# A change to a kernel

A Trainium2 kernel in raw Bass. Each change is traced through the code before it is run; then its result is given, and at the end why.

## The inputs

From the reference program:

~~~python
kernel_name = 'mk_prb_d1_jaxref_r4_c44b06'
~~~

The reference program's inputs, by name, type and shape:

~~~text
L0_attn_x: float32 [2, 2048, 256]
L0_attn_W_Q: float32 [16, 64, 256]
L0_attn_b_Q: float32 [16, 64]
L0_attn_W_K: float32 [16, 64, 256]
L0_attn_b_K: float32 [16, 64]
L0_attn_W_V: float32 [16, 64, 256]
L0_attn_b_V: float32 [16, 64]
L0_attn_W_O: float32 [16, 256, 64]
L0_attn_b_O: float32 [256]
L0_ffn_router_weight: float32 [32, 256]
L0_ffn_e_score_correction_bias: float32 [32]
L0_ffn_gate_up_proj: float32 [32, 256, 256]
L0_ffn_down_proj: float32 [32, 256, 128]
L0_ffn_shared_gate: float32 [512, 256]
L0_ffn_shared_up: float32 [512, 256]
L0_ffn_shared_down: float32 [256, 512]
~~~

## The kernel

This version passes the check below. Parts that the changes do not touch are left out, as marked.

~~~python
from contextlib import ExitStack
import concourse.bass as bass
from concourse import mybir
F32 = mybir.dt.float32
F32R = mybir.dt.float32r
BF16 = mybir.dt.bfloat16
U32 = mybir.dt.uint32
ALU = mybir.AluOpType
ACT = mybir.ActivationFunctionType
AX = mybir.AxisListType
P = 128
B, T, D = 2, 2048, 256
TOK = B * T
NT = TOK // P
DK = D // P
H, DH = 16, 64
E, K = 32, 8
I, SI = 128, 512
CAP = 512
LIMIT, SCALE, EPS = 7.0, 2.5, 1e-5
CH = 512
NC = TOK // CH
TPC = CH // P
NS = T // P
SLOTS = E * CAP
def wait_pos(eng, sem, value):
    if not isinstance(value, int) or value > 0:
        eng.wait_ge(sem, value)
def wait_apart(eng, sem, value, passed):
    if isinstance(value, int):
        wait_pos(eng, sem, value)
    else:
        eng.wait_ge(sem, value)
        eng.sem_inc(passed, 1)
class Memory:
    def __init__(self, nc, stack, tag):
        self.nc, self.stack, self.tag = nc, stack, tag
    def sb(self, name, shape, dt=F32):
        return self.stack.enter_context(self.nc.sbuf_tensor(f"{self.tag}_{name}", shape, dt))
    def ps(self, name, shape, dt=F32):
        return self.stack.enter_context(self.nc.psum_tensor(f"{self.tag}_{name}", shape, dt))
    def sem(self, name):
        return self.stack.enter_context(self.nc.semaphore(f"{self.tag}_{name}"))
    def sems(self, name, n):
        return [self.sem(f"{name}{i}") for i in range(n)]
def project_and_route(nc, io, scr, keep, ahead):
    with ExitStack() as stack:
        m = Memory(nc, stack, "pr")
        ps = m.ps("ps", [P, 8, CH])
        x_sb = m.sb("x", [P, NT, D])
        xn = m.sb("xn", [P, NT, D])
        xnT = m.sb("xnT", [P, DK, TOK])
        wq = m.sb("wq", [P, DK, H * DH])
        wk = m.sb("wk", [P, DK, H * DH])
        wv = m.sb("wv", [P, DK, H * DH])
        wg = m.sb("wg", [P, DK, SI])
        wu = m.sb("wu", [P, DK, SI])
        wd = m.sb("wd", [P, SI // P, D])
        wr = m.sb("wr", [P, DK, E])
        bq = m.sb("bq", [P, H // 2])
        bk = m.sb("bk", [P, H // 2])
        bv = m.sb("bv", [P, H * DH])
        bo = m.sb("bo", [P, D])
        eb = m.sb("eb", [P, E])
        stats = m.sb("stats", [P, NT, 6])
        moments = m.sb("moments", [P, NT, 2])
        veps = m.sb("veps", [P, NT])
        minus_half = m.sb("minus_half", [P, NT])
        rstd = m.sb("rstd", [P, NT])
        score = m.sb("score", [P, NT, E])
        mask = m.sb("mask", [P, NT, E])
        weight = m.sb("weight", [P, NT, E])
        key = m.sb("key", [P, NT, E])
        ebase = m.sb("ebase", [P, NT, E])
        tables = m.sb("tables", [P, 2, NT, E])
        ta, tb = tables[:, 0, :, :], tables[:, 1, :, :]
        maskb = m.sb("maskb", [P, NT * E], BF16)
        top = m.sb("top", [P, NT, K])
        wsum = m.sb("wsum", [P, NT])
        spare = m.sb("spare", [P, 1])
        earlier = m.sb("earlier", [P, P], BF16)
        onesb = m.sb("onesb", [P, P], BF16)
        stage_i = m.sb("stage_i", [P, 2, K], U32)
        part_hi = m.sb("part_hi", [P, 4, CH], F32R)
        part_lo = m.sb("part_lo", [P, 4, CH], F32R)
        zeros = m.sb("zeros", [P, 1024])[:, :]
        v_rows = part_hi[:, :, :].bitcast(F32)
        silu_g = score[:, :, :].rearrange("p t e -> p (t e)").rearrange("p (u c) -> p u c", c=CH)
        hid = tables[:, :, :, :].rearrange("p a t e -> p (a t e)").rearrange("p (u c) -> p u c", c=CH)
        stage_x = ebase[:, 0:2 * D // E, :].rearrange("p t e -> p (t e)").rearrange("p (q d) -> p q d", d=D)
        qk_sums = ahead["xe"][:, :, 0:CH // D, :].rearrange("p q t d -> p q (t d)")
        score_T = qk_sums[0:E, :, :]
        base = key[:, :, :].rearrange("p t e -> p (t e)").rearrange("p (t d) -> p t d", d=D)
        x_loaded = m.sems("x_loaded", 4)
        wr_loaded = m.sem("wr_loaded")
        weights_loaded = m.sem("weights_loaded")
        zero_made = m.sem("zero_made")
        zero_stored = m.sem("zero_stored")
        consts_made = m.sem("consts_made")
        stats_done = m.sem("stats_done")
        moments_done = m.sem("moments_done")
        pool_step = m.sem("pool_step")
        rstd_done = m.sem("rstd_done")
        xn_done = m.sem("xn_done")
        xt_ready = m.sem("xt_ready")
        xnT_done = m.sem("xnT_done")
        logits_done = m.sem("logits_done")
        sigmoid_done = m.sem("sigmoid_done")
        scores_turned = m.sem("scores_turned")
        score_done = m.sem("score_done")
        mask_done = m.sem("mask_done")
        counts_done = m.sem("counts_done")
        counts_read = m.sem("counts_read")
        index_done = m.sem("index_done")
        route_step = m.sem("route_step")
        staged = m.sem("staged")
        scattered = m.sems("scattered", 2)
        qk_ready = m.sem("qk_ready")
        qk_hi = m.sem("qk_hi")
        qk_lo = m.sem("qk_lo")
        qk_sum = m.sem("qk_sum")
        qk_stored = m.sems("qk_stored", 4)
        v_ready = m.sem("v_ready")
        v_summed = m.sem("v_summed")
        v_stored = m.sems("v_stored", 4)
        gu_ready = m.sem("gu_ready")
        silu_done = m.sem("silu_done")
# ... lines 128 to 132 left out
        block = stack.enter_context(nc.Block())
        XG = NT // 4
        ZR = SLOTS // P // 4
        N_WEIGHTS = 11
        ROUTED = 3
        ZEROS_FIRST = 10
        COUNTS_AT = 7
        EXPERTS_AT = 24
        def qk_units(c):
            for u in range(H):
                yield c * H + u, u, u % 2, u // 2
        @block.sync
        def _(sp):
            sp.dma_start(wr[:, :, :], io["wr"]).then_inc(wr_loaded, 16)
            for g in range(4):
                sp.dma_start(x_sb[:, g * XG:(g + 1) * XG, :],
                             io["x"][g * XG * P:(g + 1) * XG * P, :].rearrange("(t p) d -> p t d", p=P)
                             ).then_inc(x_loaded[g], 16)
            for dst, src in ((wq, io["wq"]), (wk, io["wk"]), (wv, io["wv"]), (wg, io["wg"]),
                             (wu, io["wu"]), (wd, io["wd"])):
                sp.dma_start(dst[:, :, :], src).then_inc(weights_loaded, 16)
            sp.dma_start(bq[:, :], io["bq"]).then_inc(weights_loaded, 16)
            sp.dma_start(bk[:, :], io["bk"]).then_inc(weights_loaded, 16)
            sp.dma_start(bv[:, :], io["bv"].partition_broadcast(P)).then_inc(weights_loaded, 16)
            sp.dma_start(bo[:, :], io["bo"].partition_broadcast(P)).then_inc(weights_loaded, 16)
            sp.dma_start(eb[:, :], io["eb"].partition_broadcast(P)).then_inc(weights_loaded, 16)
            sp.wait_ge(zero_made, 1)
            def zero_rows(g):
                sp.dma_start(scr["xbuf"].rearrange("(g p r) d -> g p (r d)", p=P, r=4)[g], zeros
                             ).then_inc(zero_stored, 16)
            for g in range(ZEROS_FIRST):
                zero_rows(g)
            sp.dma_start(scr["ye"][SLOTS:SLOTS + P, :], zeros[:, 0:D]).then_inc(zero_stored, 16)
            def store_qk(c):
                for n, u, is_key, pair in qk_units(c):
                    dst = scr["k"].rearrange("(x a) t -> a x t", a=2) if is_key else scr["q"]
                    wait_apart(sp, qk_lo, n + 1, sp_waits)
                    for part, src in ((0, part_hi), (1, part_lo)):
                        sp.dma_start(dst[part, pair * P:(pair + 1) * P, bass.ds(c * CH, CH)],
                                     src[:, u % 4, :].bitcast(F32)).then_inc(qk_stored[u % 4], 16)
                    if isinstance(n, int) and n % 2 and ZEROS_FIRST + n // 2 < ZR:
                        zero_rows(ZEROS_FIRST + n // 2)
            for c in range(ROUTED):
                store_qk(c)
            with sp.Fori(0, NC) as c:
                wait_apart(sp, base_done, c + 1, sp_waits)
                sp.dma_start(scr["base"][:, bass.ds(c * TPC, TPC), :], base[:, :, :]).then_inc(base_stored, 16)
            with sp.Fori(ROUTED, NC) as c:
                store_qk(c)
            for t in range(NT):
                if t == EXPERTS_AT:
                    for q in range(2):
                        sp.wait_ge(scattered[q], NT // 2 * K * 16)
                    for e in range(2):
                        load_expert(sp, io, scr, ahead, e, e)
                for half in range(2):
                    n = 2 * t + half
                    wait_apart(sp, v_summed, n + 1, sp_waits)
                    sp.dma_start(scr["v"][half * 8:half * 8 + 8, :, t, :].rearrange("h p c -> p h c"),
                                 v_rows[:, n % 4, :].rearrange("p (h c) -> p h c", c=DH)
                                 ).then_inc(v_stored[n % 4], 16)
            for n in range(4):
                sp.wait_ge(qk_stored[n], NC * H // 4 * 32)
            for n in range(4):
                sp.wait_ge(v_stored[n], 2 * NT // 4 * 16)
            sp.wait_ge(base_stored, NC * 16)
            sp.wait_ge(zero_stored, (ZR + 1) * 16)
        @block.gpsimd
        def _(pool):
            ident = keep["ident"]
            nc.gpsimd.memset(ident[:, :], 0.0)
            nc.gpsimd.memset(earlier[:, :], 1.0)
            nc.gpsimd.memset(onesb[:, :], 1.0)
            nc.gpsimd.memset(minus_half[:, :], -0.5).then_inc(pool_step, 1)
            pool.wait_ge(pool_step, 1)
            nc.gpsimd.affine_select(out=ident[:, :], in_=ident[:, :], compare_op=ALU.not_equal, fill=1.0,
                                    base=0, pattern=[[-1, P]], channel_multiplier=1)
            nc.gpsimd.affine_select(out=earlier[:, :], in_=earlier[:, :], compare_op=ALU.is_gt, fill=0.0,
                                    base=0, pattern=[[1, P]], channel_multiplier=-1)
            nc.gpsimd.iota(spare[:, :], pattern=[[0, 1]], base=SLOTS + 1, channel_multiplier=1,
                           allow_small_or_imprecise_dtypes=True)
            nc.gpsimd.iota(ebase[:, :, :], pattern=[[0, NT], [CAP, E]], base=1, channel_multiplier=0,
                           allow_small_or_imprecise_dtypes=True).then_inc(consts_made, 1)
            for g in range(4):
                tiles = slice(g * XG, (g + 1) * XG)
                wait_apart(pool, moments_done, g + 1, pool_waits)
                nc.gpsimd.tensor_scalar(veps[:, tiles], moments[:, tiles, 1], EPS, None, ALU.add
                                        ).then_inc(pool_step, 1)
                wait_apart(pool, pool_step, g + 2, pool_waits)
                nc.gpsimd.tensor_tensor(rstd[:, tiles], veps[:, tiles], minus_half[:, tiles], ALU.pow
                                        ).then_inc(rstd_done, 1)
            for c in range(ROUTED):
                for n, u, is_key, pair in qk_units(c):
                    pool.wait_ge(qk_sum, n + 1)
                    nc.gpsimd.tensor_tensor(part_lo[:, u % 4, :], qk_sums[:, u % 2, :],
                                            part_hi[:, u % 4, :].bitcast(F32), ALU.subtract).then_inc(qk_lo, 1)
            pool.wait_ge(index_done, 1)
            pool.wait_ge(zero_stored, (ZR + 1) * 16)
            def scatter(i):
                for q in range(2):
                    wait_apart(pool, scattered[q], i * (K * 16), pool_waits)
                    nc.gpsimd.tensor_copy(stage_i[:, q, :], keep["index"][:, bass.ds(2 * i + q, 1), :]
                                          .rearrange("p a k -> p (a k)"))
                    nc.gpsimd.tensor_copy(stage_x[:, q, :], xn[:, bass.ds(2 * i + q, 1), :]
                                          .rearrange("p a d -> p (a d)")).then_inc(staged, 1)
                    wait_apart(pool, staged, 2 * i + q + 1, pool_waits)
                    for k in range(K):
                        nc.gpsimd.indirect_dma_start(
                            out=scr["xbuf"][:, :],
                            out_offset=bass.IndirectOffsetOnAxis(ap=stage_i[:, q, k:k + 1], axis=0),
                            in_=stage_x[:, q, :], in_offset=None,
                            bounds_check=SLOTS - 1, oob_is_err=False).then_inc(scattered[q], 16)
            scatter(0)
            with pool.Fori(1, NT // 2) as i:
                scatter(i)
            for q in range(2):
                pool.wait_ge(scattered[q], NT // 2 * K * 16)
        @block.scalar
        def _(act):
            def sigmoid(c):
                act.wait_ge(logits_done, c + 1)
                wait_pos(act, scores_turned, c - 1)
                nc.scalar.activation(score_T[:, c % 2, :], ps[0:E, 6 + c % 2, :], ACT.Sigmoid
                                     ).then_inc(sigmoid_done, 1)
            for c in range(NC):
                for n in (2 * c, 2 * c + 1):
                    act.wait_ge(xt_ready, n + 1)
                    nc.scalar.copy(xnT[:, n % 2, c * CH:(c + 1) * CH], ps[:, n % 4, :]).then_inc(xnT_done, 1)
                if c:
                    sigmoid(c - 1)
            sigmoid(NC - 1)
            for half in range(2):
                act.wait_ge(scores_turned, (half + 1) * NC // 2)
                nc.scalar.copy(score[:, half * 16:half * 16 + 16, :],
                               ps[:, 4 + half, :].rearrange("p (t e) -> p t e", e=E)).then_inc(score_done, 1)
            def qk_high(c):
                for n, u, is_key, pair in qk_units(c):
                    bias = (bk if is_key else bq)[:, pair:pair + 1]
                    act.wait_ge(qk_ready, n + 1)
                    wait_pos(act, qk_stored[u % 4], (c * 4 + u // 4) * 32)
                    nc.scalar.activation(part_hi[:, u % 4, :], ps[:, 4 + u % 4, :], ACT.Identity, bias=bias
                                         ).then_inc(qk_hi, 1)
                    if isinstance(c, int):
                        wait_pos(act, qk_lo, n - 1)
                        nc.scalar.activation(qk_sums[:, u % 2, :], ps[:, 4 + u % 4, :], ACT.Identity, bias=bias
                                             ).then_inc(qk_sum, 1)
            for c in range(ROUTED):
                qk_high(c)
            with act.Fori(0, NC) as c:
                for u in range(4):
                    act.wait_ge(gu_ready, c * 4 + u + 1)
                    nc.scalar.activation(silu_g[:, u % 2, :], ps[:, 2 * (u % 2), :], ACT.Silu
                                         ).then_inc(silu_done, 1)
            with act.Fori(ROUTED, NC) as c:
                qk_high(c)
        @block.vector
        def _(dve):
            nc.vector.memset(zeros, 0.0).then_inc(zero_made, 1)
            for g in range(4):
                tiles = range(g * XG, (g + 1) * XG)
# ... lines 293 to 302 left out
                for t in tiles:
                    last = nc.vector.tensor_scalar(xn[:, t, :], x_sb[:, t, :], moments[:, t, 0:1],
                                                   rstd[:, t:t + 1], ALU.subtract, ALU.mult)
                    if t % TPC == TPC - 1:
                        last.then_inc(xn_done, 1)
            steps = [0]
            def link(ins):
                steps[0] += 1
                ins.then_inc(route_step, 1)
                dve.wait_ge(route_step, steps[0])
            dve.wait_ge(xn_done, NC)
            dve.wait_ge(weights_loaded, N_WEIGHTS * 16)
            link(nc.vector.tensor_tensor(x_sb[:, :, :], x_sb[:, :, :],
                                         bo[:, :].unsqueeze(1).to_broadcast([P, NT, D]), ALU.add))
            dve.wait_ge(score_done, 2)
            link(nc.vector.tensor_tensor(key[:, :, :], score[:, :, :],
                                         eb[:, :].unsqueeze(1).to_broadcast([P, NT, E]), ALU.add))
            for t in range(NT):
                last = nc.vector.max(top[:, t, :], key[:, t, :])
            link(last)
            for t in range(NT):
                last = nc.vector.match_replace(ta[:, t, :], top[:, t, :], key[:, t, :], -3.0e38)
            link(last)
            nc.vector.tensor_tensor(maskb[:, :].rearrange("p (t e) -> p t e", e=E), ta[:, :, :], key[:, :, :],
                                    ALU.not_equal).then_inc(mask_done, 1)
            link(nc.vector.tensor_tensor(mask[:, :, :], ta[:, :, :], key[:, :, :], ALU.not_equal))
            link(nc.vector.tensor_tensor(weight[:, :, :], score[:, :, :], mask[:, :, :], ALU.mult))
            link(nc.vector.tensor_reduce(wsum[:, :], weight[:, :, :], AX.X, ALU.add))
            link(nc.vector.tensor_scalar(wsum[:, :], wsum[:, :], 1e-20, None, ALU.add))
            link(nc.vector.reciprocal(wsum[:, :], wsum[:, :]))
            link(nc.vector.tensor_tensor(weight[:, :, :], weight[:, :, :],
                                         wsum[:, :].unsqueeze(2).to_broadcast([P, NT, E]), ALU.mult))
            nc.vector.tensor_scalar(weight[:, :, :], weight[:, :, :], SCALE, None, ALU.mult)
            dve.wait_ge(counts_done, 1)
            counts = ps[:, 2:4, :].rearrange("p b (t e) -> p (b t) e", e=E)
            within = ps[:, 0:2, :].rearrange("p b (t e) -> p (b t) e", e=E)
            link(nc.vector.tensor_copy(ta[:, :, :], counts))
            a, b = ta, tb
            for s in (1, 2, 4, 8, 16):
                nc.vector.tensor_copy(b[:, 0:s, :], a[:, 0:s, :])
                link(nc.vector.tensor_tensor(b[:, s:NT, :], a[:, s:NT, :], a[:, 0:NT - s, :], ALU.add))
                a, b = b, a
            link(nc.vector.tensor_tensor(b[:, :, :], counts, a[:, :, :], ALU.subtract))
            nc.vector.tensor_tensor(a[:, :, :], within, b[:, :, :], ALU.subtract).then_inc(counts_read, 1)
            dve.wait_ge(counts_read, 1)
            link(nc.vector.scalar_tensor_tensor(out=b[:, :, :], in0=a[:, :, :], scalar=float(CAP),
                                                in1=mask[:, :, :], op0=ALU.is_lt, op1=ALU.mult))
            dve.wait_ge(consts_made, 1)
            link(nc.vector.tensor_tensor(a[:, :, :], a[:, :, :], ebase[:, :, :], ALU.add))
            link(nc.vector.tensor_tensor(key[:, :, :], a[:, :, :], b[:, :, :], ALU.mult))
            for t in range(NT):
                last = nc.vector.max(top[:, t, :], key[:, t, :])
            link(last)
            rows = ta[:, 0:K, :].rearrange("p k e -> p (k e)")
            flat = top[:, :, :].rearrange("p t k -> p (t k)")
            link(nc.vector.tensor_scalar(rows, flat, 0.0, spare[:, :], ALU.is_equal, ALU.mult))
            nc.vector.scalar_tensor_tensor(out=keep["index"][:, :, :].rearrange("p t k -> p (t k)"), in0=rows,
                                           scalar=-1.0, in1=flat, op0=ALU.add, op1=ALU.add
                                           ).then_inc(index_done, 1)
            dve.wait_ge(index_done, 1)
            for k in range(K):
                link(nc.vector.tensor_tensor(ta[:, :, :], key[:, :, :],
                                             top[:, :, k:k + 1].to_broadcast([P, NT, E]), ALU.is_equal))
                link(nc.vector.tensor_tensor(tb[:, :, :], ta[:, :, :], weight[:, :, :], ALU.mult))
                nc.vector.tensor_reduce(keep["gain"][:, :, k:k + 1], tb[:, :, :], AX.X, ALU.add)
            def shared(c):
                for u in range(4):
                    dve.wait_ge(silu_done, c * 4 + u + 1)
                    if u == 0:
                        wait_pos(dve, down_ready, c)
                    nc.vector.tensor_tensor(hid[:, u, :], silu_g[:, u % 2, :], ps[:, 2 * (u % 2) + 1, :],
                                            ALU.mult).then_inc(hid_done, 1)
                dve.wait_ge(down_ready, c + 1)
                wait_pos(dve, base_stored, c * 16)
                for h in range(2):
                    last = nc.vector.tensor_tensor(base[:, 2 * h:2 * h + 2, :],
                                                   ps[:, 4 + h, :].rearrange("p (t d) -> p t d", d=D),
                                                   x_sb[:, bass.ds(c * TPC + 2 * h, 2), :], ALU.add)
                last.then_inc(base_done, 1)
            shared(0)
            with dve.Fori(1, NC) as c:
                shared(c)
            dve.wait_ge(qk_lo, ROUTED * H)
            with dve.Fori(ROUTED, NC) as c:
# ... lines 387 to 400 left out
        def _(pe):
            def logits(c):
                pe.wait_ge(xnT_done, 2 * c + 2)
                wait_pos(pe, sigmoid_done, c - 1)
                for k in range(DK):
                    last = nc.tensor.matmul(ps[0:E, 6 + c % 2, :], wr[:, k, :], xnT[:, k, c * CH:(c + 1) * CH],
                                            start=(k == 0), stop=(k == DK - 1))
                last.then_inc(logits_done, 1)
            def turn_scores(c):
                pe.wait_ge(sigmoid_done, c + 1)
                for t in range(c * TPC, (c + 1) * TPC):
                    last = nc.tensor.transpose(ps[:, 4 + t // 16, (t % 16) * E:(t % 16 + 1) * E],
                                               score_T[:, c % 2, t % TPC * P:(t % TPC + 1) * P],
                                               keep["ident"][0:E, 0:E])
                last.then_inc(scores_turned, 1)
# ... lines 416 to 434 left out
            def counts():
                pe.wait_ge(mask_done, 1)
                for h in range(2):
                    nc.tensor.matmul(ps[:, h, :], earlier[:, :], maskb[:, h * 512:(h + 1) * 512],
                                     start=True, stop=True)
                    last = nc.tensor.matmul(ps[:, 2 + h, :], onesb[:, :], maskb[:, h * 512:(h + 1) * 512],
                                            start=True, stop=True)
                last.then_inc(counts_done, 1)
            pe.wait_ge(weights_loaded, N_WEIGHTS * 16)
# ... lines 444 to 480 left out
            pe.wait_ge(qk_lo, ROUTED * H)
            shared(0, True)
            with pe.Fori(1, NC - 1) as c:
                shared(c, True)
            shared(NC - 1, False)
            pe.wait_ge(base_done, NC)
            with pe.Fori(ROUTED, NC) as c:
                qk(c)
            for n in range(2 * NT):
# ... lines 490 to 495 left out
                last.then_inc(v_ready, 1)
def load_expert(sp, io, scr, ahead, e, q):
    sp.dma_start(ahead["xe"][:, q, :, :], scr["xbuf"][bass.ds(e * CAP, CAP), :]
                 .rearrange("(t p) d -> p t d", p=P)).then_inc(ahead["loaded"][q], 16)
    sp.dma_start(ahead["gu"][:, q, :, :], io["gu"][bass.ds(e, 1), :, :, :]
                 .rearrange("a p k o -> p (a k) o")).then_inc(ahead["loaded"][q], 16)
    sp.dma_start(ahead["dn"][:, q, :], io["dn"][bass.ds(e, 1), :, :]
                 .rearrange("a p d -> p (a d)")).then_inc(ahead["loaded"][q], 16)
def run_experts(nc, io, scr, keep, ahead, start):
    with ExitStack() as stack:
        m = Memory(nc, stack, "ex")
        ps = m.ps("ps", [P, 8, CH])
        CT = CAP // P
# ... lines 509 to 511 left out
        up = m.sb("up", [P, 2, CAP])
        silu_g = m.sb("silu_g", [P, 2, CAP])
        hid = m.sb("hid", [P, 2, CAP])
        dn_old = m.sb("dn_old", [P, 2, D])
        ye = start["acc"][:, TILES // 2:, :].rearrange("p (q t) d -> p q t d", q=2)
        stored = start["ye_stored"]
        turned = m.sem("turned")
# ... lines 519 to 530 left out
        def _(sp):
            def load(i):
                for q in range(2):
                    e = 2 * i + q
                    wait_apart(sp, turned, 2 * i + q - 1, sp_waits)
                    wait_apart(sp, gu_ready, 2 * i + q - 1, sp_waits)
                    wait_apart(sp, dn_kept, 2 * i + q - 1, sp_waits)
                    load_expert(sp, io, scr, ahead, e, q)
            for part in range(2):
                load_k(sp, scr, start, 0, 0, 0, part)
            load_q(sp, scr, start, 0, 0, 0)
            with sp.Fori(1, E // 2) as i:
                load(i)
        @block.gpsimd
        def _(pool):
            def store(i):
                for q in range(2):
                    e = 2 * i + q
                    wait_apart(pool, ye_done, 2 * i + q + 1, pool_waits)
                    pool.dma_start(scr["ye"][bass.ds(e * CAP, CAP), :].rearrange("(t p) d -> p t d", p=P),
                                   ye[:, q, :, :]).then_inc(stored[q], 16)
            with pool.Fori(0, E // 2) as i:
                store(i)
        @block.scalar
        def _(act):
            def turn(i, q):
                n = 2 * i + q
                act.wait_ge(turned, n + 1)
                nc.scalar.copy(xeT[:, q, :, :], ps[:, 0:2, :]).then_inc(xeT_done, 1)
            def down(i, q):
                n = 2 * i + q
                act.wait_ge(down_ready, n + 1)
                wait_pos(act, stored[q], i * 16)
                nc.scalar.copy(ye[:, q, :, :].rearrange("p t d -> p (t d)"),
                               ps[:, 2:4, :].rearrange("p b c -> p (b c)")).then_inc(ye_done, 1)
            def silu(i, q):
                n = 2 * i + q
                act.wait_ge(gate_done, n + 1)
                nc.scalar.activation(silu_g[:, q, :], gate[:, q, :], ACT.Silu).then_inc(silu_done, 1)
            for q in range(2):
                turn(0, q)
                silu(0, q)
            def both(i):
                for q in range(2):
                    turn(i, q)
                    down(i - 1, q)
                    silu(i, q)
            both(1)
            with act.Fori(2, E // 2) as i:
                both(i)
            for q in range(2):
                down(E // 2 - 1, q)
        @block.vector
        def _(dve):
            def hidden(i):
                for q in range(2):
                    n = 2 * i + q
                    dve.wait_ge(gu_ready, n + 1)
                    wait_pos(dve, down_ready, n - 1)
                    nc.vector.tensor_copy(dn_old[:, q, :], dn[:, q, :]).then_inc(dn_kept, 1)
                    nc.vector.tensor_scalar(gate[:, q, :], ps[:, 4 + 2 * q, :], LIMIT, None, ALU.min
                                            ).then_inc(gate_done, 1)
                    nc.vector.tensor_scalar(up[:, q, :], ps[:, 5 + 2 * q, :], LIMIT, -LIMIT, ALU.min, ALU.max
                                            ).then_inc(up_done, 1)
                    dve.wait_ge(up_done, n + 1)
                    dve.wait_ge(silu_done, n + 1)
                    nc.vector.tensor_tensor(hid[:, q, :], silu_g[:, q, :], up[:, q, :], ALU.mult
                                            ).then_inc(hid_done, 1)
            hidden(0)
            with dve.Fori(1, E // 2) as i:
                hidden(i)
        @block.tensor
        def _(pe):
            def turn(i, q):
                pe.wait_ge(loaded[q], i * 48 + 48)
                wait_pos(pe, xeT_done, 2 * i + q)
                for k in range(DK):
                    for t in range(CT):
                        last = nc.tensor.transpose(ps[:, k, t * P:(t + 1) * P],
                                                   xe[:, q, t, k * P:(k + 1) * P], keep["ident"][:, :])
                last.then_inc(turned, 1)
            def gate_up(i, q):
                n = 2 * i + q
                pe.wait_ge(xeT_done, n + 1)
                wait_pos(pe, up_done, n - 1)
                for side in range(2):
                    for k in range(DK):
                        last = nc.tensor.matmul(ps[:, 4 + 2 * q + side, :], gu[:, q, k, side * I:(side + 1) * I],
                                                xeT[:, q, k, :], start=(k == 0), stop=(k == DK - 1))
                last.then_inc(gu_ready, 1)
            def down(i, q):
                n = 2 * i + q
                pe.wait_ge(hid_done, n + 1)
                pe.wait_ge(dn_kept, n + 1)
                wait_pos(pe, ye_done, n)
                for t in range(CT):
                    last = nc.tensor.matmul(ps[:, 2 + t // 2, (t % 2) * D:(t % 2 + 1) * D],
                                            hid[:, q, t * P:(t + 1) * P], dn_old[:, q, :], start=True, stop=True)
                last.then_inc(down_ready, 1)
            for q in range(2):
                turn(0, q)
                gate_up(0, q)
            def both(i):
                for q in range(2):
                    turn(i, q)
                    down(i - 1, q)
                    gate_up(i, q)
            both(1)
            with pe.Fori(2, E // 2) as i:
                both(i)
            for q in range(2):
                down(E // 2 - 1, q)
GT = 4
TILES = T // P
GROUPS = TILES // GT
QD = P // 32
MOVED = 14
TURNED = NS - MOVED
PV_LAG = 2 * GT + 1
OUT_LAG = 3 * GT + 2
LAST = OUT_LAG + TILES
PV_PLACES = ((12, 16), (0, 4), (4, 8), (8, 12))
FETCHED = {2: (0, 2), 6: (2, 5), 10: (5, 8)}
SCALED = {6: (0, 2), 10: (2, 5), 14: (5, 8)}
ADDED = {8: (0, 2), 12: (2, 5), 15: (5, 8)}
RING = 4
FIRST_TILES = (14, 15, 13, 12)
ACROSS = (0, 2, 1, 3)
EARLY = ((0, 2), (4, 6))
LATE = (2, 4)
PV_BANK, TURN_BANK = 6, 7
def load_q(sp, scr, start, b, h, g):
    for part, dst in ((0, start["q_hh"]), (1, start["q_ll"])):
        src = scr["q"][part, bass.ds(h * DH, DH), b * T + g * CH:b * T + (g + 1) * CH]
        sp.dma_start(dst[:, g % 2, :].bitcast(F32), src.unsqueeze(1).to_broadcast([DH, 2, CH])
                     ).then_inc(start["q_loaded"][g % 2], 16)
def load_k(sp, scr, start, b, h, side, part):
    keys = slice(part * T // 2, (part + 1) * T // 2)
    sp.dma_start(start["k_hl"][:, side, keys].bitcast(F32),
                 scr["k"][bass.ds(h * P, P), b * T + part * T // 2:b * T + (part + 1) * T // 2]
                 ).then_inc(start["k_loaded"][side], 16)
def attend(nc, io, scr, keep, ahead, start):
    with ExitStack() as stack:
# ... lines 674 to 718 left out
        g_staged = m.sem("g_staged")
        gathered = m.sems("gathered", 3)
        g_scaled = m.sem("g_scaled")
        g_added = m.sem("g_added")
# ... lines 723 to 747 left out
        def over_heads(eng, body):
            for b in range(B):
                for s in slots(b, 0):
                    body(b, 0, s)
                with nc.Fori(0, H // 2 - 1, engines=[eng.engine], hint_back_edge=True,
                             head_slot={eng.engine: 0}) as i:
                    for u in (1, 2):
                        for s in slots(b, (i, u)):
                            body(b, (i, u), s)
                for s in slots(b, H - 1):
                    body(b, H - 1, s)
        def exchanges(head, g):
            return (head * (GROUPS // 2) + g // 2 + 1) * (QD * (QD - 1) * 16)
        @block.sync
        def _(sp):
            def next_q(b, h, g):
                group = (b * H + h) * GROUPS + g
                wait_apart(sp, late_scored, GT * (group - 1), sp_waits)
                load_q(sp, scr, start, b, h, g)
            def next_k(b, h, side, part):
                wait_apart(sp, late_scored, (b * H + h - 1) * TILES, sp_waits)
                load_k(sp, scr, start, b, h, side, part)
            def load_v(b, h, place):
                wait_apart(sp, pv_done, GT * ((b * H + h) * GROUPS - 1) + place + 1, sp_waits)
                first, end = PV_PLACES[place]
                sp.dma_start(v[:, first:end, :],
                             scr["v"][bass.ds(h, 1), :, b * NS + first:b * NS + end, :]
                             .rearrange("a p t c -> p (a t) c")).then_inc(v_loaded[place], 16)
            def load_wo(b, h, side):
                wait_apart(sp, projected, (b * H + h - 1) * TILES + 1, sp_waits)
                sp.dma_start(wo[:, side, :], io["wo"][bass.ds(h, 1), :, :].rearrange("a p d -> p (a d)")
                             ).then_inc(wo_loaded[side], 16)
# ... lines 780 to 788 left out
            def load_base(b, q):
                tiles = slice(q * GT, (q + 1) * GT)
                if b:
                    sp.wait_ge(first_stored[q], 16)
                elif q == GROUPS // 2:
                    for side in range(2):
                        sp.wait_ge(start["ye_stored"][side], E // 2 * 16)
                sp.dma_start(acc[:, tiles, :], scr["base"][:, b * TILES + q * GT:b * TILES + (q + 1) * GT, :]
                             ).then_inc(base_loaded[q], 16)
            def store_first(q):
                sp.wait_ge(added, (H - 1) * TILES + (q + 1) * GT)
                sp.dma_start(io["out"][q * GT * P:(q + 1) * GT * P, :].rearrange("(t p) d -> p t d", p=P),
                             acc[:, q * GT:(q + 1) * GT, :]).then_inc(first_stored[q], 16)
# ... lines 802 to 812 left out
            def store_out(b):
                for t in range(TILES):
                    sp.wait_ge(added, ((b + 1) * H - 1) * TILES + t + 1)
                    sp.dma_start(io["out"][(b * TILES + t) * P:(b * TILES + t + 1) * P, :], acc[:, t, :]
                                 ).then_inc(out_stored, 16)
# ... lines 818 to 843 left out
                        head_loads(b, 2 * i + u, u % 2, (b, 2 * i + u - 1), (b, 2 * i + u + 1))
                head_loads(b, H - 1, 1, (b, H - 2), (b + 1, 0) if b + 1 < B else None)
            exchange(B - 1, H - 1, GROUPS - 1)
            store_out(B - 1)
            sp.wait_ge(out_stored, TILES * 16)
            for q in range(GROUPS):
                sp.wait_ge(first_stored[q], 16)
        def row(k):
            return rows_first[:, k, :] if k < K // 2 else rows_last[:, k - K // 2, :]
        def wait_gathered(eng, n, slot, passed):
            first, end = FETCHED[slot]
            wait_apart(eng, gathered[slot // GT], n * (end - first) * 16 + (end - first) * 16, passed)
        @block.gpsimd
        def _(pool):
            def fetch(b, s):
                h, n = s["h"], s["head"]
                first, end = FETCHED[s["s"]]
                if first == 0:
                    tile = b * TILES + h
                    nc.gpsimd.tensor_copy(g_index[:, :], keep["index"][:, bass.ds(tile, 1), :]
                                          .rearrange("p a k -> p (a k)"))
                    nc.gpsimd.tensor_copy(g_gain[:, :], keep["gain"][:, bass.ds(tile, 1), :]
                                          .rearrange("p a k -> p (a k)")).then_inc(g_staged, 1)
                    wait_apart(pool, g_staged, n + 1, pool_waits)
                for k in range(first, end):
                    nc.gpsimd.indirect_dma_start(
                        out=row(k), out_offset=None, in_=scr["ye"][:, :],
                        in_offset=bass.IndirectOffsetOnAxis(ap=g_index[:, k:k + 1], axis=0),
                        bounds_check=SLOTS + P - 1, oob_is_err=True).then_inc(gathered[s["s"] // GT], 16)
            def routed(b, s):
                h, n = s["h"], s["head"]
                first, end = ADDED[s["s"]]
                into = acc[:, bass.ds(h, 1), :].rearrange("p a d -> p (a d)")
                for k in range(first, end):
                    wait_apart(pool, g_scaled, n * K + k + 1, pool_waits)
                    nc.gpsimd.tensor_tensor(into, into, row(k), ALU.add).then_inc(g_added, 1)
                    wait_apart(pool, g_added, n * K + k + 1, pool_waits)
            def diagonal(group, parity, half):
                wait_apart(pool, blocks_done, GT * (group + 1), pool_waits)
                wait_apart(pool, pv_done, GT * (group - 1), pool_waits)
                for r in (2 * half, 2 * half + 1):
                    nc.gpsimd.tensor_copy(moved[r * 32:(r + 1) * 32, parity, r, :, :, :],
                                          blocks[r * 32:(r + 1) * 32, parity, r, :, :, :]).then_inc(diag_done, 1)
                wait_apart(pool, diag_done, QD * group + 2 * half + 2, pool_waits)
            def body(b, h, s):
                i = s["s"]
                if i == 0 and isinstance(h, tuple) and h[1] == 1:
                    for q in range(GROUPS):
                        pool.wait_ge(base_loaded[q], 16 * (b + 1))
                if s["out"]:
                    group, g, j, behind = s["out"]
                    n, t = group * GT + j, g * GT + j
                    if h == 0 and not behind:
                        pool.wait_ge(base_loaded[t // GT], 16 * (b + 1))
                    wait_apart(pool, scaled, n + 1, pool_waits)
                    nc.gpsimd.tensor_tensor(acc[:, t, :], acc[:, t, :], scaled_sb[:, t % RING, :], ALU.add
                                            ).then_inc(added, 1)
                    wait_apart(pool, added, n + 1, pool_waits)
                if h == 0 and i in ADDED:
                    pool.wait_ge(base_loaded[0], 16 * (b + 1))
                if s["pv"] and s["pv"][2] == 0:
                    group, g, _ = s["pv"]
                    tiles = slice(g * GT, (g + 1) * GT)
                    wait_apart(pool, early_exp, GT * (group + 1), pool_waits)
                    nc.gpsimd.tensor_tensor(total[:, tiles], half_sum[:, tiles, 0], half_sum[:, tiles, 1], ALU.add
                                            ).then_inc(sum_step, 1)
                    wait_apart(pool, sum_step, group + 1, pool_waits)
# ... lines 911 to 922 left out
        def _(pe):
            def score(s, half):
# ... lines 925 to 936 left out
                for u, bank in enumerate(range(*banks)):
                    c = 2 * half + u
                    for q, first in ((q_hh, True), (q_ll, False)):
                        last = nc.tensor.matmul(ps[:, bank, :], q[:, g % 2, j * P:(j + 1) * P],
                                                k_hl[:, side, c * CH:(c + 1) * CH],
# ... lines 942 to 973 left out
            def project(s):
# ... lines 975 to 982 left out
                for side in (0, DH):
                    last = nc.tensor.matmul(ps[side:side + DH, TURN_BANK, 0:D],
                                            oT[:, g % 2, j * P + side:j * P + side + DH], wo[:, s["out_side"], :],
                                            start=True, stop=True)
                last.then_inc(projected, 1)
            def body(b, h, s):
                if s["late"]:
                    transpose(s)
                if s["scores"]:
                    score(s, 0)
                    score(s, 1)
                if s["out"]:
                    project(s)
                if s["pv"]:
                    times_v(s)
            over_heads(pe, body)
        @block.scalar
        def _(act):
            def take(s):
                group, parity, j = s["turn"]
                act.wait_ge(turned, s["tile"])
                wait_pos(act, pv_done, GT * (group - 2) + 1)
                nc.scalar.copy(turned_sb[:, parity, :, :, j, :],
                               ps[:, TURN_BANK, 0:TURNED * P].rearrange("p (t r c) -> p t r c", r=QD, c=32)).then_inc(copied, 1)
            def exponent(s, half):
                i, tile = s["s"], s["tile"]
                wait_pos(act, blocks_done, tile - 1)
                if half == 1:
                    act.wait_ge(max_done, tile + 1)
                    wait_pos(act, turned, tile - 1)
                    banks, done = LATE, late_exp
                else:
                    banks, done = EARLY[i % 2], early_exp
                nc.scalar.activation(prob[:, i % 2, half * 1024:(half + 1) * 1024],
                                     ps[:, banks[0]:banks[1], :].rearrange("p b c -> p (b c)"),
                                     ACT.Exp, bias=neg_max[:, i % 2:i % 2 + 1], scale=DH ** -0.5,
                                     accum_out=half_sum[:, i % TILES, half:half + 1]).then_inc(done, 1)
            def scale_out(s):
                group, g, j, _ = s["out"]
                n, t = group * GT + j, g * GT + j
                act.wait_ge(projected, n + 1)
                if j == 0:
                    act.wait_ge(inv_done, group + 1)
                wait_pos(act, added, n + 1 - (RING if s["s"] >= 2 else 2))
                nc.scalar.activation(scaled_sb[:, t % RING, :], ps[:, TURN_BANK, 0:D], ACT.Identity,
                                     scale=inv[:, t:t + 1]).then_inc(scaled, 1)
            def body(b, h, s):
                if s["out"]:
                    scale_out(s)
                if s["scores"]:
                    exponent(s, 1)
                if s["turn"]:
                    take(s)
                if s["scores"]:
                    exponent(s, 0)
                if s["pv"] and s["pv"][2] == GT - 1:
                    group, g, _ = s["pv"]
                    act.wait_ge(pv_done, GT * (group + 1))
                    wait_pos(act, projected, GT * (group - 1) + 1)
                    nc.scalar.copy(oT[:, g % 2, :].rearrange("p (j r c) -> p r j c", r=QD, c=32),
                                   ps[:, PV_BANK, :].rearrange("p (r j c) -> p r j c", j=GT, c=32)
                                   ).then_inc(oT_done, 1)
                if s["s"] in SCALED:
                    first, end = SCALED[s["s"]]
                    wait_gathered(act, s["head"], s["s"] - 4, act_waits)
                    for k in range(first, end):
                        nc.scalar.activation(row(k), row(k), ACT.Identity, scale=g_gain[:, k:k + 1]
                                             ).then_inc(g_scaled, 1)
            over_heads(act, body)
        @block.vector
        def _(dve):
            def maximum(s, half):
                i, tile = s["s"], s["tile"]
                dve.wait_ge(late_scored if half else early_scored, tile + 1)
                banks = LATE if half else EARLY[i % 2]
                nc.vector.tensor_reduce(half_max[:, i % 2, half:half + 1], ps[:, banks[0]:banks[1], :],
                                        AX.XY, ALU.max).then_inc(max_step, 1)
                if half == 1:
                    dve.wait_ge(max_step, 2 * tile + 2)
                    wait_pos(dve, early_exp, tile - 1)
                    nc.vector.tensor_scalar(neg_max[:, i % 2:i % 2 + 1], half_max[:, i % 2, 0:1],
                                            half_max[:, i % 2, 1:2], -(DH ** -0.5), ALU.max, ALU.mult
                                            ).then_inc(max_done, 1)
            def turn_blocks(s):
                group, parity, j = s["turn"]
                g = (s["s"] - 1) // GT % GROUPS
                back = 1 if s["s"] == 0 else 0
                dve.wait_ge(early_exp, s["tile"])
                if j == 0:
                    wait_pos(dve, exchanged[parity], exchanges(s["head"] - back, g) - QD * (QD - 1) * 16)
                    wait_pos(dve, diag_done, QD * (group - 1))
                nc.vector.transpose(blocks[:, parity, :, j, :, :].rearrange("p c t k -> p t c k"),
                                    prob[:, (s["s"] - 1) % 2, 0:MOVED * P].rearrange("p (t c k) -> p t c k", c=QD, k=32)
                                    ).then_inc(blocks_done, 1)
            def body(b, h, s):
                if s["scores"]:
                    maximum(s, 0)
                    maximum(s, 1)
                if s["turn"]:
                    turn_blocks(s)
                if s["pv"] and s["pv"][2] == 3:
                    group, g, _ = s["pv"]
                    tiles = slice(g * GT, (g + 1) * GT)
                    dve.wait_ge(sum_step, group + 1)
                    nc.vector.reciprocal(inv[:, tiles], total[:, tiles]).then_inc(inv_done, 1)
            over_heads(dve, body)
def build(nc, io):
    scr = {
        "xbuf": nc.dram_tensor("xbuf", (SLOTS, D), F32, kind="Internal").ap(),
        "ye": nc.dram_tensor("ye", (SLOTS + P, D), F32, kind="Internal").ap(),
        "q": nc.dram_tensor("q_parts", (2, H * DH, TOK), F32, kind="Internal").ap(),
        "k": nc.dram_tensor("k_parts", (H * P, TOK), F32, kind="Internal").ap(),
        "v": nc.dram_tensor("v_rows", (H, P, NT, DH), F32, kind="Internal").ap(),
        "base": nc.dram_tensor("base", (P, NT, D), F32, kind="Internal").ap(),
    }
    with ExitStack() as stack:
        m = Memory(nc, stack, "keep")
        keep = {
            "ident": m.sb("ident", [P, P]),
            "index": m.sb("index", [P, NT, K], U32),
            "gain": m.sb("gain", [P, NT, K]),
        }
        with ExitStack() as across:
            n = Memory(nc, across, "ahead")
            ahead = {
                "xe": n.sb("xe", [P, 2, CAP // P, D]),
                "gu": n.sb("gu", [P, 2, DK, 2 * I]),
                "dn": n.sb("dn", [P, 2, D]),
                "loaded": n.sems("loaded", 2),
            }
            project_and_route(nc, io, scr, keep, ahead)
            start = {
                "q_hh": n.sb("q_hh", [P, 2, CH], F32R),
                "q_ll": n.sb("q_ll", [P, 2, CH], F32R),
                "k_hl": n.sb("k_hl", [P, 2, T], F32R),
                "q_loaded": n.sems("q_loaded", 2),
                "acc": n.sb("acc", [P, TILES, D]),
                "ye_stored": n.sems("ye_stored", 2),
                "k_loaded": n.sems("k_loaded", 2),
            }
            run_experts(nc, io, scr, keep, ahead, start)
            attend(nc, io, scr, keep, ahead, start)
def kernel(**inputs):
    import numpy as np
# ... lines 1127 to 1129 left out
    def halves(w):
        return w.T.reshape(DK, P, -1).transpose(1, 0, 2)
# ... lines 1132 to 1150 left out
    }
    nc = bacc.Bacc("TRN2", target_bir_lowering=False, num_devices=1)
    arrays, io = {}, {}
    for name, v in laid.items():
        v = np.ascontiguousarray(v)
        arrays[f"in_{name}"] = v
        io[name] = nc.dram_tensor(f"in_{name}", v.shape, mybir.dt.from_np(v.dtype), kind="ExternalInput").ap()
    io["out"] = nc.dram_tensor("out", (TOK, D), F32, kind="ExternalOutput").ap()
# ... lines 1159 to 1162 left out
~~~

## The check

Each version is built for the chip and then run in the instruction-level simulator with its race detector on. The run must end, and the outputs must be finite and agree with the reference within bounds. A version can fail by a data race, a semaphore race, a deadlock, NaN or inf, wrong values, a read of memory that it has not written, or a refusal by the build. The simulator fills memory that was never written with NaN and refuses most reads of bytes that still belong to an earlier tile.

## Change 1, to the kernel above

~~~diff
--- before.py
+++ after.py
@@ -23,6 +23,7 @@
 TPC = CH // P
 NS = T // P
 SLOTS = E * CAP
+SPARE = 2 * K * P
 def wait_pos(eng, sem, value):
     if not isinstance(value, int) or value > 0:
         eng.wait_ge(sem, value)
@@ -77,7 +78,7 @@
         maskb = m.sb("maskb", [P, NT * E], BF16)
         top = m.sb("top", [P, NT, K])
         wsum = m.sb("wsum", [P, NT])
-        spare = m.sb("spare", [P, 1])
+        spare = m.sb("spare", [P, 2 * K])
         earlier = m.sb("earlier", [P, P], BF16)
         onesb = m.sb("onesb", [P, P], BF16)
         stage_i = m.sb("stage_i", [P, 2, K], U32)
@@ -96,6 +97,7 @@
         weights_loaded = m.sem("weights_loaded")
         zero_made = m.sem("zero_made")
         zero_stored = m.sem("zero_stored")
+        spare_zeroed = m.sem("spare_zeroed")
         consts_made = m.sem("consts_made")
         stats_done = m.sem("stats_done")
         moments_done = m.sem("moments_done")
@@ -158,11 +160,10 @@
             sp.dma_start(eb[:, :], io["eb"].partition_broadcast(P)).then_inc(weights_loaded, 16)
             sp.wait_ge(zero_made, 1)
             def zero_rows(g):
-                sp.dma_start(scr["xbuf"].rearrange("(g p r) d -> g p (r d)", p=P, r=4)[g], zeros
+                sp.dma_start(scr["xbuf"][0:SLOTS, :].rearrange("(g p r) d -> g p (r d)", p=P, r=4)[g], zeros
                              ).then_inc(zero_stored, 16)
             for g in range(ZEROS_FIRST):
                 zero_rows(g)
-            sp.dma_start(scr["ye"][SLOTS:SLOTS + P, :], zeros[:, 0:D]).then_inc(zero_stored, 16)
             def store_qk(c):
                 for n, u, is_key, pair in qk_units(c):
                     dst = scr["k"].rearrange("(x a) t -> a x t", a=2) if is_key else scr["q"]
@@ -174,6 +175,9 @@
                         zero_rows(ZEROS_FIRST + n // 2)
             for c in range(ROUTED):
                 store_qk(c)
+            for g in range(SPARE // P // 4):
+                sp.dma_start(scr["ye"][SLOTS:SLOTS + SPARE, :].rearrange("(g p r) d -> g p (r d)", p=P, r=4)[g], zeros
+                             ).then_inc(spare_zeroed, 16)
             with sp.Fori(0, NC) as c:
                 wait_apart(sp, base_done, c + 1, sp_waits)
                 sp.dma_start(scr["base"][:, bass.ds(c * TPC, TPC), :], base[:, :, :]).then_inc(base_stored, 16)
@@ -196,7 +200,8 @@
             for n in range(4):
                 sp.wait_ge(v_stored[n], 2 * NT // 4 * 16)
             sp.wait_ge(base_stored, NC * 16)
-            sp.wait_ge(zero_stored, (ZR + 1) * 16)
+            sp.wait_ge(zero_stored, ZR * 16)
+            sp.wait_ge(spare_zeroed, SPARE // P // 4 * 16)
         @block.gpsimd
         def _(pool):
             ident = keep["ident"]
@@ -209,8 +214,8 @@
                                     base=0, pattern=[[-1, P]], channel_multiplier=1)
             nc.gpsimd.affine_select(out=earlier[:, :], in_=earlier[:, :], compare_op=ALU.is_gt, fill=0.0,
                                     base=0, pattern=[[1, P]], channel_multiplier=-1)
-            nc.gpsimd.iota(spare[:, :], pattern=[[0, 1]], base=SLOTS + 1, channel_multiplier=1,
-                           allow_small_or_imprecise_dtypes=True)
+            nc.gpsimd.iota(spare[:, :], pattern=[[P, 2 * K]], base=SLOTS + 1,
+                           channel_multiplier=1, allow_small_or_imprecise_dtypes=True)
             nc.gpsimd.iota(ebase[:, :, :], pattern=[[0, NT], [CAP, E]], base=1, channel_multiplier=0,
                            allow_small_or_imprecise_dtypes=True).then_inc(consts_made, 1)
             for g in range(4):
@@ -227,7 +232,7 @@
                     nc.gpsimd.tensor_tensor(part_lo[:, u % 4, :], qk_sums[:, u % 2, :],
                                             part_hi[:, u % 4, :].bitcast(F32), ALU.subtract).then_inc(qk_lo, 1)
             pool.wait_ge(index_done, 1)
-            pool.wait_ge(zero_stored, (ZR + 1) * 16)
+            pool.wait_ge(zero_stored, ZR * 16)
             def scatter(i):
                 for q in range(2):
                     wait_apart(pool, scattered[q], i * (K * 16), pool_waits)
@@ -241,7 +246,7 @@
                             out=scr["xbuf"][:, :],
                             out_offset=bass.IndirectOffsetOnAxis(ap=stage_i[:, q, k:k + 1], axis=0),
                             in_=stage_x[:, q, :], in_offset=None,
-                            bounds_check=SLOTS - 1, oob_is_err=False).then_inc(scattered[q], 16)
+                            bounds_check=SLOTS + SPARE - 1, oob_is_err=True).then_inc(scattered[q], 16)
             scatter(0)
             with pool.Fori(1, NT // 2) as i:
                 scatter(i)
@@ -355,7 +360,10 @@
             link(last)
             rows = ta[:, 0:K, :].rearrange("p k e -> p (k e)")
             flat = top[:, :, :].rearrange("p t k -> p (t k)")
-            link(nc.vector.tensor_scalar(rows, flat, 0.0, spare[:, :], ALU.is_equal, ALU.mult))
+            link(nc.vector.scalar_tensor_tensor(out=rows.rearrange("p (n s) -> p n s", s=2 * K),
+                                                in0=flat.rearrange("p (n s) -> p n s", s=2 * K), scalar=0.0,
+                                                in1=spare[:, :].unsqueeze(1).to_broadcast([P, NT // 2, 2 * K]),
+                                                op0=ALU.is_equal, op1=ALU.mult))
             nc.vector.scalar_tensor_tensor(out=keep["index"][:, :, :].rearrange("p t k -> p (t k)"), in0=rows,
                                            scalar=-1.0, in1=flat, op0=ALU.add, op1=ALU.add
                                            ).then_inc(index_done, 1)
@@ -869,7 +877,7 @@
                     nc.gpsimd.indirect_dma_start(
                         out=row(k), out_offset=None, in_=scr["ye"][:, :],
                         in_offset=bass.IndirectOffsetOnAxis(ap=g_index[:, k:k + 1], axis=0),
-                        bounds_check=SLOTS + P - 1, oob_is_err=True).then_inc(gathered[s["s"] // GT], 16)
+                        bounds_check=SLOTS + SPARE - 1, oob_is_err=True).then_inc(gathered[s["s"] // GT], 16)
             def routed(b, s):
                 h, n = s["h"], s["head"]
                 first, end = ADDED[s["s"]]
@@ -1088,8 +1096,8 @@
             over_heads(dve, body)
 def build(nc, io):
     scr = {
-        "xbuf": nc.dram_tensor("xbuf", (SLOTS, D), F32, kind="Internal").ap(),
-        "ye": nc.dram_tensor("ye", (SLOTS + P, D), F32, kind="Internal").ap(),
+        "xbuf": nc.dram_tensor("xbuf", (SLOTS + SPARE, D), F32, kind="Internal").ap(),
+        "ye": nc.dram_tensor("ye", (SLOTS + SPARE, D), F32, kind="Internal").ap(),
         "q": nc.dram_tensor("q_parts", (2, H * DH, TOK), F32, kind="Internal").ap(),
         "k": nc.dram_tensor("k_parts", (H * P, TOK), F32, kind="Internal").ap(),
         "v": nc.dram_tensor("v_rows", (H, P, NT, DH), F32, kind="Internal").ap(),
~~~

### Trace

1. The diff, hunk by hunk.
   - `SPARE = 2 * K * P` = 2·8·128 = 2048.
   - The `spare` tile grows from `[P, 1]` to `[P, 2 * K]` = `[128, 16]` F32.
   - New semaphore `spare_zeroed`.
   - `zero_rows` now views `xbuf[0:SLOTS, :]`. The single zero store into `ye[SLOTS:SLOTS + P]` on `zero_stored` is removed.
   - After the static `store_qk` trips, SP issues `SPARE // P // 4` stores of `zeros` into `ye`, on `spare_zeroed`.
   - SP's closing wait becomes `ZR * 16` plus a wait on `spare_zeroed`.
   - The `iota` for `spare` takes pattern `[[P, 2 * K]]`.
   - Pool's wait before scattering becomes `ZR * 16`.
   - The scatter's bound becomes `SLOTS + SPARE - 1`, with `oob_is_err=True`.
   - On the vector engine a `tensor_scalar` with pointer `spare` becomes a `scalar_tensor_tensor` with a broadcast `spare`.
   - The gather's bound in `attend` becomes `SLOTS + SPARE - 1`.
   - `xbuf` and `ye` both get `SLOTS + SPARE` rows.

2. Space: does the wider tile still fit?
   - `x`, `xn`, `xnT`: 3·32768 = 98304. `wq`, `wk`, `wv`: 24576. `wg`, `wu`: 8192. `wd`: 4096.
   - `wr` 256, `bq` and `bk` 64, `bv` 4096, `bo` 1024, `eb` 128. `stats` 768, `moments` 256, `veps`/`minus_half`/`rstd` 384.
   - Five tables of 4096 give 20480, `tables` 8192, `maskb` 2048, `top` 1024, `wsum` 128.
   - The two bf16 matrices 512, `stage_i` 64, `part_hi` and `part_lo` 16384, `zeros` 4096.
   - Without `spare` this is 195072 bytes. `keep` adds 2560 and `ahead` adds 8192 + 4096 + 2048 = 14336, for 211968.
   - The new `spare` is 64 bytes, giving 212032. The Trainium skill gives about 208 KiB usable per partition, about 212,800 bytes, so about 800 bytes remain. Lines 128 to 132 are unseen; names used but not printed there include `hid_done`, `down_ready`, `base_done` and `base_stored`, all semaphores.

3. Zero stores of `xbuf`: does the lowered wait still cover every one?
   - `ZR = SLOTS // P // 4` = 16384/512 = 32. `ZEROS_FIRST` gives g = 0..9.
   - In `store_qk`, `if isinstance(n, int) and n % 2 and ZEROS_FIRST + n // 2 < ZR` fires for n = 1 (g = 10), n = 3 (g = 11), n = 21 (g = 20) and n = 43 (g = 31). n = 45 would give 32 and is refused. That is 22 more, hence 32 stores and 512 increments.
   - `ZR * 16` = 512 is the full total, and the removed `ye` store was the only other incrementer of `zero_stored`. No early completion of another DMA can fill the count.
   - Can Pool block SP here? SP's static units need `qk_lo` up to 48. Pool issues those 48 subtractions before its wait on `zero_stored`, so no cycle forms.

4. Zero rows of `ye`: are all reachable ones written before a gather?
   - 2048/128/4 = 4 trips. Each destination is `[128, 4·256]` and `zeros` is `[128, 1024]`, so shapes agree. Group g covers rows 16384 + 512g to 16384 + 512g + 511, ending at 18431.
   - `zeros` is memset once, SP passed `zero_made` earlier, and `zeros` has its own tile that no view in the printed lines reuses.
   - Increments total 64, and `sp.wait_ge(spare_zeroed, SPARE // P // 4 * 16)` asks for 64. The wait stands at the end of this block, before the `zeros` allocation is released and before `run_experts` and `attend`.
   - `run_experts` writes `ye[bass.ds(e * CAP, CAP)]`, last row 31·512 + 511 = 16383, so it never touches the spare rows.

5. The `iota`: values and ordering.
   - `spare[p, s] = 16385 + 128·s + p`. At p = 0, s = 0 it is 16385; at p = 127, s = 15 it is 18432. All are exact in fp32.
   - Is the write ordered before the vector read? The `ebase` iota follows on the same engine and carries `consts_made`. The Trainium skill describes the GPSIMD queue as strict FIFO, with each core working through its own 16 partitions. Completion needs all eight cores. Both iotas write partition-locally, and `dve.wait_ge(consts_made, 1)` stands before the read.

6. The new vector instruction.
   - `rows` holds 8·32 = 256 contiguous elements and `flat` 32·8 = 256. Split with s = 16, each is `[128, 16, 16]`. `spare[:, :].unsqueeze(1).to_broadcast([P, NT // 2, 2 * K])` is also `[128, 16, 16]`.
   - All operands are SBUF tiles from partition 0, so the differing-quadrant hazard is absent. The scalar is an immediate 0.0 and there are two tensor inputs, which is within the engine's two streams.
   - Computed: `(flat == 0) * spare`. Flat position t·8 + k has s = (t mod 2)·8 + k: t = 0, k = 0 gives 0; t = 17, k = 3 gives 11; t = 31, k = 7 gives 15.
   - Does `ta` still have a reader? After five swaps `b` is `ta`; its last read is the `key` product, which is linked, as is `max`. The `link` on the new instruction precedes the index write.
   - Index = rows − 1 + flat. A kept entry gives flat − 1, its slot. A dropped entry gives 16384 + 128·s + p, maximum 18431.

7. Scatter bounds and collisions.
   - The bound is 16384 + 2048 − 1 = 18431, equal to the largest index, and `xbuf` has 18432 rows. `oob_is_err=True` therefore meets no out-of-range index.
   - Dropped entries formerly wrote nothing; now they write. Can two writes in flight hit one row? Within one DMA, p differs. Across k of one tile, s differs. Tiles 2i + q with q = 0 use s in 0..7 and q = 1 uses 8..15.
   - The same s recurs at i + 1 for the same q. There `wait_apart(pool, scattered[q], i * (K * 16), pool_waits)` demands 128 at i = 1, 1024 at i = 8 and 1920 at i = 15, all earlier increments of that q. Repeated rows are ordered.
   - Kept rows remain unique by the slot counting, and their zeroing is complete by step 3.

8. Unwritten memory: spare rows of `xbuf` are not zeroed. Does anything read them? `load_expert` reads `xbuf[bass.ds(e * CAP, CAP)]`, ending at row 16383. They are write-only, so their initial NaN stays unseen.

9. Gather and values.
   - `fetch` uses the same indices, with maximum 18431 inside `ye`'s 18432 rows. A dropped entry reads a zero row.
   - Its gain comes from `key == top`, which for 0 sums the weights of every zero key. Those are finite, so gain times zero adds nothing. Kept keys are distinct positive values, so their gains are unaltered.

10. Weighing.
    - The riskiest new access is the write of dropped entries into shared `xbuf` rows, recurring every second tile. It is closed by the wait on `scattered[q]` together with the 2·K spare columns.
    - Next is the delayed zeroing of `ye`, closed by the wait for 64 on `spare_zeroed`. Space is tight but adds up. No fault is expected, and the forecast is a pass.

Verdict before the run: it passes the check (chance of passing: 93 in 100).

### Result

The version passed the check. It also gave the right result on a Trainium2 chip.

## Why change 1 passed

A near version failed with a data race:

~~~text
RaceCondition: Single-core race (core 0)
WRITE(xbuf) without proper synchronization with prior op WRITE(xbuf) that updates pr_scattered0 to 336, but this WRITE only waited on pr_scattered0 >= 256. Both are SDMA packets (numbered per (queue, engine) ring, over the whole run, in the order their producers registered them): prior is packet #36 on SWDGE queue 0 (qPoolDynamic) engine 8; current is packet #37 on SWDGE queue 0 (qPoolDynamic) engine 8: same ring (engine 8), but no packet from #36 up to (not including) #37 carries DMB or WB, and a bit on the later packet itself orders nothing before it. Remedy: DMB or WB on the earlier packet  [cut]
[cut]
~~~

From that version to this one (the hunks that bear on the fault; 6 others are left out):

~~~diff
--- before.py
+++ after.py
@@ -24,4 +24,5 @@
 NS = T // P
 SLOTS = E * CAP
+SPARE = 2 * K * P
 def wait_pos(eng, sem, value):
     if not isinstance(value, int) or value > 0:
@@ -78,5 +79,5 @@
         top = m.sb("top", [P, NT, K])
         wsum = m.sb("wsum", [P, NT])
-        spare = m.sb("spare", [P, 1])
+        spare = m.sb("spare", [P, 2 * K])
         earlier = m.sb("earlier", [P, P], BF16)
         onesb = m.sb("onesb", [P, P], BF16)
@@ -210,6 +215,6 @@
             nc.gpsimd.affine_select(out=earlier[:, :], in_=earlier[:, :], compare_op=ALU.is_gt, fill=0.0,
                                     base=0, pattern=[[1, P]], channel_multiplier=-1)
-            nc.gpsimd.iota(spare[:, :], pattern=[[0, 1]], base=SLOTS + 1, channel_multiplier=1,
-                           allow_small_or_imprecise_dtypes=True)
+            nc.gpsimd.iota(spare[:, :], pattern=[[P, 2 * K]], base=SLOTS + 1,
+                           channel_multiplier=1, allow_small_or_imprecise_dtypes=True)
             nc.gpsimd.iota(ebase[:, :, :], pattern=[[0, NT], [CAP, E]], base=1, channel_multiplier=0,
                            allow_small_or_imprecise_dtypes=True).then_inc(consts_made, 1)
@@ -242,5 +247,5 @@
                             out_offset=bass.IndirectOffsetOnAxis(ap=stage_i[:, q, k:k + 1], axis=0),
                             in_=stage_x[:, q, :], in_offset=None,
-                            bounds_check=SLOTS + P - 1, oob_is_err=True).then_inc(scattered[q], 16)
+                            bounds_check=SLOTS + SPARE - 1, oob_is_err=True).then_inc(scattered[q], 16)
             scatter(0)
             with pool.Fori(1, NT // 2) as i:
@@ -356,5 +361,8 @@
             rows = ta[:, 0:K, :].rearrange("p k e -> p (k e)")
             flat = top[:, :, :].rearrange("p t k -> p (t k)")
-            link(nc.vector.tensor_scalar(rows, flat, 0.0, spare[:, :], ALU.is_equal, ALU.mult))
+            link(nc.vector.scalar_tensor_tensor(out=rows.rearrange("p (n s) -> p n s", s=2 * K),
+                                                in0=flat.rearrange("p (n s) -> p n s", s=2 * K), scalar=0.0,
+                                                in1=spare[:, :].unsqueeze(1).to_broadcast([P, NT // 2, 2 * K]),
+                                                op0=ALU.is_equal, op1=ALU.mult))
             nc.vector.scalar_tensor_tensor(out=keep["index"][:, :, :].rearrange("p t k -> p (t k)"), in0=rows,
                                            scalar=-1.0, in1=flat, op0=ALU.add, op1=ALU.add
@@ -1089,6 +1097,6 @@
 def build(nc, io):
     scr = {
-        "xbuf": nc.dram_tensor("xbuf", (SLOTS + P, D), F32, kind="Internal").ap(),
-        "ye": nc.dram_tensor("ye", (SLOTS + P, D), F32, kind="Internal").ap(),
+        "xbuf": nc.dram_tensor("xbuf", (SLOTS + SPARE, D), F32, kind="Internal").ap(),
+        "ye": nc.dram_tensor("ye", (SLOTS + SPARE, D), F32, kind="Internal").ap(),
         "q": nc.dram_tensor("q_parts", (2, H * DH, TOK), F32, kind="Internal").ap(),
         "k": nc.dram_tensor("k_parts", (H * P, TOK), F32, kind="Internal").ap(),
~~~

The delicate place is the scatter: a dropped entry now writes a real row of `xbuf`, where the original's `bounds_check=SLOTS - 1, oob_is_err=False` skipped it.

In the near version `spare` was `[P, 1]`, so each dropped entry of partition p had index `SLOTS + p`, whatever its k or tile. Its message fits: the prior WRITE brings `pr_scattered0` to 336 = 21·16, the fifth scatter (k = 4) of i = 2, q = 0. The later WRITE had waited only for 256 = 2·128, the wait at the start of that trip. No wait stands between the eight scatters of one tile, so two dropped entries of one partition hit one row. The pair is likely two k of one tile; the message names no k. Sharing ring 8 did not help. The Trainium skill also says that two DMAs through the same engine are not ordered.

Here `pattern=[[P, 2 * K]]` and the `[P, NT // 2, 2 * K]` broadcast give index 16384 + 128·s + p, with s = (t mod 2)·8 + k. Rows differ across k and across the two tiles of a pair. A row recurs only at the next trip of the same q, after `wait_apart(pool, scattered[q], i * (K * 16), pool_waits)`. That rule, from message and skill: unordered DMA writes to the same bytes race, and distinct bytes or a semaphore wait between them removes that.

The trace in hindsight. The forecast was right. Step 7 decided it: distinct s within a trip for each k and each q, and a wait for 128, 1024 or 1920 (i = 1, 8, 15) before s recurs; the near version's failure lies exactly there. Step 6 supplied the index that step 7 needs. Step 2 touched the left-out lines 128 to 132, where it took the unseen names for semaphores; the completed build settles that the space suffices, at 212032 of about 212,800 bytes on the printed sum. The pass also agrees with step 9, that a dropped entry adds only a zero row.

To carry over. When scatter entries once skipped by a bounds check are sent to real spare rows, count how many DMAs can be in flight between semaphore waits and check that each names its own row, even for rows nobody reads.
